# A change to a kernel

A Trainium2 kernel in raw Bass. Each change is traced through the code before it is run; then its result is given, and at the end why.

## The inputs

From the reference program:

~~~python
kernel_name = 'mk_cond_seq_d2_seqx_r4_11c476'
~~~

The reference program's inputs, by name, type and shape:

~~~text
x: float32 [64, 64, 256]
cond_1024: float32 [64, 256]
mask_BxSxSx11_ik0: int32 [64, 64, 64, 11]
L0_cond_W_self: float32 [256, 512]
L0_cond_b_self: float32 [256]
L0_cond_w_bias: float32 [11]
L0_cond_b_bias: float32 []
L0_cond_Wq: float32 [2, 256, 256]
L0_cond_bq: float32 [2, 256]
L0_cond_Wk: float32 [2, 256, 256]
L0_cond_bk: float32 [2, 256]
L0_cond_Wout: float32 [2, 16, 16, 256]
L0_cond_bout: float32 [2, 256]
L1_cond_Wqkv: float32 [256, 768]
L1_cond_bqkv: float32 [768]
L1_cond_Wproj: float32 [256, 256]
L1_cond_bproj: float32 [256]
L1_cond_W1: float32 [256, 1024]
L1_cond_b1: float32 [1024]
L1_cond_W2: float32 [1024, 256]
L1_cond_b2: float32 [256]
L1_cond_Wt: float32 [256, 1536]
L1_cond_bt: float32 [1536]
L1_cond_g1: float32 [256]
L1_cond_be1: float32 [256]
L1_cond_g2: float32 [256]
L1_cond_be2: float32 [256]
~~~

## The kernel

This version passes the check below. Parts that the changes do not touch are left out, as marked.

~~~python
from contextlib import ExitStack
import numpy as np
import concourse.bass as bass
import concourse.mybir as mybir
F32 = mybir.dt.float32
F32R = mybir.dt.float32r
I32 = mybir.dt.int32
ALU = mybir.AluOpType
ACT = mybir.ActivationFunctionType
AX = mybir.AxisListType
NB = 64
N = 64
T = NB * N
M = 20
L = 11
GB = 4
GT = GB * N
NG = NB // GB
NT = 2 * NG
NEG = -9000000000000000.0
EPS = 1e-05
VEC = {}
# ... lines 23 to 27 left out
NV = _at
ROWS = ("bself", "bo0", "bo1", "btg1", "bproj", "btg2", "b2")
HP = 32
VE = 4 * 17
TERMS = ((0, 0), (0, 1), (1, 0))
def build(nc, xT, x, adj, condT, wSx_in, wSq_in, wL0, wT, wA, wM1, wM2, vecs, rows, ident_in, out):
    def dram(name, shape):
        t = nc.dram_tensor(name, shape, F32)
        return t.ap() if hasattr(t, "ap") else t
# ... lines 37 to 39 left out
    with ctx:
        def sem(name):
            return ctx.enter_context(nc.semaphore(name))
        def sems(name, n):
            return [sem(f"{name}{i}") for i in range(n)]
        PS = ctx.enter_context(nc.psum_tensor("PS", [128, 8, 512], F32))
        def sb(name, shape, dt=F32, on=ctx):
            return on.enter_context(nc.sbuf_tensor(name, shape, dt))
# ... lines 48 to 52 left out
        X = sb("X", [128, NT, 256])
# ... lines 54 to 106 left out
                oTf = sb("oTf", [128, 2, GT], on=sa)
# ... lines 108 to 128 left out
        TP = Xw[:, 1536:2048].rearrange("p (c b) -> p c b", c=8)
# ... lines 130 to 141 left out
        s_th, s_K1, s_Q1, s_V1, s_S1, s_T1, s_O1, s_R1, s_pj, s_m1, s_m2 = (
            sem(n) for n in ("s_th", "s_K1", "s_Q1", "s_V1", "s_S1", "s_T1", "s_O1", "s_R1", "s_pj", "s_m1", "s_m2"))
        s_warm, s_setup, s_wql, s_bo, s_si, s_silu, s_tp, s_ab, s_gs, s_qs = (
            sem(n) for n in ("s_warm", "s_setup", "s_wql", "s_bo", "s_si", "s_silu", "s_tp", "s_ab", "s_gs", "s_qs"))
# ... lines 146 to 151 left out
        s_ce, s_q4, s_wqh, s_adf, s_sfT, s_v0, s_q0, s_p, s_pt, s_wah, s_w1h, s_w2h = (
            sem(n) for n in ("s_ce", "s_q4", "s_wqh", "s_adf", "s_sfT", "s_v0", "s_q0", "s_p", "s_pt", "s_wah", "s_w1h", "s_w2h"))
        s_hf, s_q1, s_v1, s_e1, s_pt1, s_ot, s_g = (
            sem(n) for n in ("s_hf", "s_q1", "s_v1", "s_e1", "s_pt1", "s_ot", "s_g"))
        s_half, s_sfh, s_sfl, s_zk, s_zv, s_vo, s_zk1, s_zv1, s_vo1, s_l1, s_sub, s_oa, s_us, s_u, s_wal, s_w1l, s_w2l = (
            sem(n) for n in ("s_half", "s_sfh", "s_sfl", "s_zk", "s_zv", "s_vo", "s_zk1", "s_zv1", "s_vo1", "s_l1", "s_sub", "s_oa", "s_us",
                             "s_u", "s_wal", "s_w1l", "s_w2l"))
        s_pw, s_hh, s_hl, s_xb, s_x2, s_oh, s_ol, s_xb2, s_x3 = (
            sem(n) for n in ("s_pw", "s_hh", "s_hl", "s_xb", "s_x2", "s_oh", "s_ol", "s_xb2", "s_x3"))
        def v(name, c=0, w=1):
            a = VEC[name][0] + c
            return vec[:, a:a + w]
        def spread(ap, n):
            return ap.unsqueeze(len(ap.shape)).to_broadcast([*ap.shape, n])
        xTv = xT.rearrange("(c p) t -> p c t", p=128)
        xv = x.rearrange("(t p) f -> p t f", p=128)
        outv = out.rearrange("(t p) f -> p t f", p=128)
        adjv = adj.rearrange("(i p) c -> p i c", p=128)
        block = ctx.enter_context(nc.Block())
        def values_bank(g):
            return 2 if g == NG - 1 else 3
        def bank(g, q):
            return (q if q < 2 else 2 + q) if g == 0 else 4 + (q + 2) % 4
        @block.sync
        def _(e):
            def load_x(g):
                e.dma_start(xs[g % 3][:, :, :], xTv[:, :, g * GT:(g + 1) * GT]).then_inc(d_x[g % 3], 16)
            def load_adj(g):
                e.dma_start(ad[:, :, :], adjv[:, 2 * g:2 * g + 2, :]).then_inc(d_ad, 16)
            def load_query(g):
                q4 = qb_mem[g * GB:(g + 1) * GB, :].rearrange("(i b) f -> b i f", b=2)
                for b in range(2):
                    e.dma_start(qbt[64 * b:64 * b + 64, :, :], q4[b].unsqueeze(0).to_broadcast([64, 2, 256])
                                ).then_inc(d_qb, 16)
            def load_gate(g):
                q4 = gate_mem[g * GB:(g + 1) * GB, 0:512].rearrange("(i b) f -> b i f", b=2)
                for b in range(2):
                    e.dma_start(gt[g % 2][64 * b:64 * b + 64, :, :], q4[b].unsqueeze(0).to_broadcast([64, 2, 512])
                                ).then_inc(d_gt[g % 2], 16)
            def load_gate_mlp(g):
                q4 = gate_mem[g * GB:(g + 1) * GB, 512:1024].rearrange("(i b) f -> b i f", b=2)
                for b in range(2):
                    e.dma_start(gtm[g % 2][64 * b:64 * b + 64, :, :], q4[b].unsqueeze(0).to_broadcast([64, 2, 512])
                                ).then_inc(d_gtm[g % 2], 16)
            def store(g):
                for t in (2 * g, 2 * g + 1):
                    e.wait_ge(s_x3, t + 1)
                    e.dma_start(outv[:, t, :], X[:, t, :]).then_inc(d_out, 16)
            def gat(s):
                if 1 <= s < NG - 2:
                    e.wait_ge(s_self, 2 * s)
                    load_x(s + 2)
                if 2 <= s < NG - 1:
                    e.wait_ge(s_sf, 2 * s + 2)
                    load_query(s + 1)
                if 2 <= s <= NG + 1:
                    g = s - 2
                    if g == 2:
                        e.wait_ge(s_bo, 2)
                    if g == 3:
                        e.wait_ge(s_ab, 8)
                    e.dma_start(X[:, 2 * g:2 * g + 2, :], xv[:, 2 * g:2 * g + 2, :]).then_inc(d_xt[g % 2], 16)
                if s == 1:
                    e.wait_ge(s_wql, 1)
                    e.dma_start(wAs, wA).then_inc(d_q, 16)
                if 1 <= s < NG:
                    e.wait_ge(s_adf, s)
                    load_adj(s)
                if 1 <= s <= NG:
                    g = s - 1
                    e.wait_ge(s_kr, g // 2 + 1)
                    if g >= 2:
                        e.wait_ge(s_S, 2 * (g - 1))
                    if g < 2:
                        e.wait_ge(s_zk, 2)
                    for k in range(8):
                        e.dma_start(Kd0[g % 2][16 * k:16 * k + 16, :, :, 20 * (k % 4):20 * (k % 4) + 20].rearrange(
                            "p c b m -> p (c b) m"), Kr[16 * k:16 * k + 16, g % 2, :, :].rearrange(
                                "p c (b m) -> p (c b) m", m=M)).then_inc(d_kd0[g % 2], 16)
                if s == 3:
                    e.wait_ge(s_gs, 2)
                    e.dma_start(gate_mem, gS).then_inc(d_gm, 16)
                if s == 5:
                    e.wait_ge(d_gm, 16)
            def att(s):
                if 1 <= s <= NG:
                    g = s - 1
                    e.wait_ge(s_k1, g + 1)
                    if g == 0:
                        e.wait_ge(s_zk1, 2)
                    for k in range(8):
                        e.dma_start(Kd1[g % 2][16 * k:16 * k + 16, :, :, 64 * (k % 2):64 * (k % 2) + 64].rearrange(
                            "p c b k -> p (c b) k"), k1[g % 2][16 * k:16 * k + 16, :, :].rearrange(
                                "p c (b k) -> p (c b) k", k=N)).then_inc(d_kd1[g % 2], 16)
                if s == 2:
                    e.wait_ge(s_x1, NT)
                    e.dma_start(wm1, wM1).then_inc(d_m1, 16)
                    e.dma_start(wm2, wM2).then_inc(d_m2, 16)
                    load_gate(0)
                    load_gate(1)
                if 5 <= s <= NG + 2:
                    e.wait_ge(s_x2, s - 4)
                    load_gate(s - 3)
                if s == 12:
                    load_gate_mlp(0)
                    load_gate_mlp(1)
            def mlp(s):
                if s <= NG:
                    e.wait_ge(s_x3, 2 * (s - 2))
                    load_gate_mlp(s - 1)
                store(s - 2)
# ... lines 263 to 297 left out
        def _(e):
            def turn(out, x):
                return e.transpose(out, x, ident[:, :])
            def product(out, weights, acts, n):
                for j in range(n):
                    for p, q in TERMS:
                        last = e.matmul(out, weights(p, j), acts(q, j), start=j == 0 and p + q == 0,
                                        stop=j == n - 1 and p == 1)
                return last
# ... lines 307 to 327 left out
            def all_query_parts():
                for j in range(2):
                    a = e.matmul(PS[0:64, 3, 0:256], cT[:, j, :], wSq[:, j, :], start=j == 0, stop=j == 1)
                a.then_inc(s_qbm, 1)
# ... lines 332 to 444 left out
            def gat(s):
                a = s - 2
                if s < NG:
                    features(s, 0)
                    features(s, 1)
                if s == 1:
                    all_query_parts()
                if 0 <= a < NG:
                    scores(a, 0)
                if 1 <= a <= NG:
                    outputs(a - 1, 1)
                if s % 2:
                    turn_features(s)
                if 1 <= s <= NG:
                    values(s - 1)
                if s % 2:
                    keys(s)
                if 0 <= a < NG:
                    scores(a, 1)
                if 1 <= s <= NG:
                    queries(s - 1, 0)
                if s % 2 == 0 and s < NG:
                    turn_features(s)
                if 0 <= a < NG:
                    weights_turned(a, 0)
                if 1 <= s <= NG:
                    queries(s - 1, 1)
                if 0 <= a < NG:
                    outputs(a, 0)
                    weights_turned(a, 1)
                if s == 1:
                    modulation()
            def turn_norm(n):
                e.wait_ge(s_xn, 2 * n + 2)
                if n:
                    e.wait_ge(s_hf, n)
                else:
                    e.wait_ge(s_v0, NG - 1)
                for i in range(2):
                    for c in range(2):
                        a = turn(PS[:, 3, c * GT + i * 128:c * GT + (i + 1) * 128], xn[n % 2][:, i, c * 128:(c + 1) * 128])
                a.then_inc(s_th, 1)
            def scores1(g, i):
                if i == 0:
                    e.wait_ge(s_q1, g + 1)
                    e.wait_ge(d_kd1[g % 2], 128 * (g // 2 + 1))
                    if g:
                        e.wait_ge(s_pt1, 2 * g)
                    else:
                        e.wait_ge(s_o, NT)
                else:
                    e.wait_ge(s_d1, 2 * g + 1)
                for c in range(2):
                    for b in range(2):
                        for r in range(4):
                            a = e.matmul(PS[64 * b:64 * b + 64, 4 + r, c * 128:(c + 1) * 128],
                                         q1[g % 2][32 * r:32 * r + 32, c, (2 * i + b) * N:(2 * i + b + 1) * N],
                                         Kd1[g % 2][32 * r:32 * r + 32, c, 2 * i + b, :], start=True, stop=True)
                a.then_inc(s_S1, 1)
            def keys1(g):
                e.wait_ge(s_hl, g + 1)
                if g == 0:
                    e.wait_ge(s_wal, 4)
                    e.wait_ge(s_q0, 2 * NG - 1)
                elif g >= 4:
                    e.wait_ge(s_y, g - 3)
                else:
                    e.wait_ge(s_k1, g)
                for c in range(2):
                    a = product(PS[:, 0, c * GT:(c + 1) * GT],
                                lambda p, j: wAr[:, p, j, 256 + c * 128:256 + (c + 1) * 128],
                                lambda p, j: h[g % 2][:, p, j, :], 2)
                a.then_inc(s_K1, 1)
            def queries1(g):
                if g >= 3:
                    e.wait_ge(s_ot, g - 2)
                elif g:
                    e.wait_ge(s_q1, g)
                else:
                    e.wait_ge(s_q0, 2 * NG)
                for c in range(2):
                    a = product(PS[:, 1, c * GT:(c + 1) * GT], lambda p, j: wAr[:, p, j, c * 128:(c + 1) * 128],
                                lambda p, j: h[g % 2][:, p, j, :], 2)
                a.then_inc(s_Q1, 1)
            def values1(g):
                if g == 0:
                    e.wait_ge(s_v0, NG)
                elif g >= 2:
                    e.wait_ge(s_o1, 2 * (g - 1))
                else:
                    e.wait_ge(s_v1, 1)
                for i in range(2):
                    a = product(PS[:, 2, i * 256:(i + 1) * 256], lambda p, j: h[g % 2][:, p, j, i * 128:(i + 1) * 128],
                                lambda q, j: wAr[:, q, j, 768:1024], 2)
                a.then_inc(s_V1, 1)
            def weights_turned1(g, i):
                t = 2 * g + i
                e.wait_ge(s_e1, t + 1)
                if i == 0:
                    e.wait_ge(s_d1, t + 2)
                p = E1[i][:, :, :].rearrange("p h k -> p (h k)")
                for k in range(8):
                    a = turn(PS[:, 4 + 2 * i + k // 4, k % 4 * 128:(k % 4 + 1) * 128], p[:, k * 128:(k + 1) * 128])
                a.then_inc(s_T1, 1)
            def outputs1(g, i):
                t = 2 * g + i
                e.wait_ge(s_pt1, t + 1)
                if i == 0 and g < NG - 1:
                    e.wait_ge(s_v1, g + 2)
                else:
                    e.wait_ge(s_o1, t)
                for p in range(8):
                    for b in range(2):
                        a = e.matmul(PS[64 * b:64 * b + 64, 2, 34 * p:34 * p + 34], PT1[i][:, p, 64 * b:64 * b + 64],
                                     Vd1[g % 2][:, 2 * i + b, p, :], start=True, stop=True)
                a.then_inc(s_O1, 1)
            def turn_outputs(g):
                e.wait_ge(s_o1, 2 * g + 2)
                if g < NG - 2:
                    e.wait_ge(s_q1, g + 3)
                elif g == NG - 2:
                    e.wait_ge(s_g, 4)
                else:
                    e.wait_ge(s_ot, g)
                for i in range(2):
                    for c in range(2):
                        a = turn(PS[:, 1, c * GT + i * 128:c * GT + (i + 1) * 128], o1[i][:, c * 128:(c + 1) * 128])
                a.then_inc(s_R1, 1)
            def projection(g):
                e.wait_ge(s_ol, g + 1)
                if g < NG - 3:
                    e.wait_ge(s_k1, g + 4)
                elif g == NG - 3:
                    e.wait_ge(s_g, 2)
                elif g == NG - 2:
                    e.wait_ge(s_y, g)
                else:
                    e.wait_ge(s_y2, 1)
                for i in range(2):
                    for j in range(2):
                        for p, q in TERMS:
                            a = e.matmul(PS[:, 0, i * 256:(i + 1) * 256], oT[:, q, j, i * 128:(i + 1) * 128],
                                         wAr[:, p, j, 512:768], start=j == 0 and p + q == 0, stop=j == 1 and p == 1)
                a.then_inc(s_pj, 1)
            def att(s):
                a = s - 2
                scores1(a, 0)
                outputs1(a - 1, 0)
                if s > 3:
                    turn_norm(s)
                keys1(s - 1)
                scores1(a, 1)
                outputs1(a - 1, 1)
                queries1(s - 1)
                weights_turned1(a, 0)
                values1(s - 1)
                weights_turned1(a, 1)
                if a >= 2:
                    projection(a - 2)
                turn_outputs(a - 1)
            def hidden(g, q):
                if q == 0:
                    e.wait_ge(s_hl, NG + g + 1)
                    if g == 0:
                        e.wait_ge(s_w1l, 4)
                k = bank(g, q)
                if g:
                    if g == 1 and q < 2:
                        e.wait_ge(s_pt1, NT)
                    else:
                        e.wait_ge(s_g, 8 * (g - 1) + 2 * q + 2)
                elif q == 0:
                    e.wait_ge(s_y, NG - 3)
                elif q == 1:
                    e.wait_ge(s_ot, NG - 2)
                else:
                    e.wait_ge(s_pt1, NT - 1)
                for c in range(2):
                    m = 2 * q + c
                    a = product(PS[:, k, c * GT:(c + 1) * GT], lambda p, j: w1r[:, p, j, m * 128:(m + 1) * 128],
                                lambda p, j: h[g % 2][:, p, j, :], 2)
                a.then_inc(s_m1, 1)
            def second(g, i):
                if g == 0:
                    e.wait_ge(s_w2l, 4)
                e.wait_ge(s_gl, 4 * (g + 1))
                if g < 2 and i == 0:
                    e.wait_ge(s_y, NG - 1 + g)
                elif g < 1:
                    e.wait_ge(s_ot, NG)
                else:
                    e.wait_ge(s_y2, 2 * (g - 1) + i + 1)
                for j in range(8):
                    for p, q in TERMS:
                        a = e.matmul(PS[:, i, 0:256], g2[g % 2][:, q, j, i * 128:(i + 1) * 128], w2r[:, p, j, :],
                                     start=j == 0 and p + q == 0, stop=j == 7 and p == 1)
                a.then_inc(s_m2, 1)
# ... lines 642 to 661 left out
            for s in range(1, NG):
                gat(s)
            turn_norm(0)
            gat(NG)
            turn_norm(1)
            keys1(0)
            queries1(0)
            scores(NG - 1, 0)
            values1(0)
            outputs(NG - 2, 1)
            scores(NG - 1, 1)
            weights_turned(NG - 1, 0)
            turn_norm(2)
            keys1(1)
            outputs(NG - 1, 0)
            weights_turned(NG - 1, 1)
            queries1(1)
            outputs(NG - 1, 1)
            turn_norm(3)
            scores1(0, 0)
            values1(1)
            scores1(0, 1)
            weights_turned1(0, 0)
            weights_turned1(0, 1)
            for s in range(3, NG + 1):
                att(s)
            scores1(NG - 1, 0)
            outputs1(NG - 2, 0)
            hidden(0, 0)
            scores1(NG - 1, 1)
            outputs1(NG - 2, 1)
            hidden(0, 1)
            turn_norm(NG + 1)
            weights_turned1(NG - 1, 0)
            weights_turned1(NG - 1, 1)
            projection(NG - 3)
            turn_outputs(NG - 2)
            hidden(0, 2)
            hidden(0, 3)
            outputs1(NG - 1, 0)
            hidden(1, 0)
            outputs1(NG - 1, 1)
            turn_norm(NG + 2)
            hidden(1, 1)
            projection(NG - 2)
            hidden(1, 2)
            turn_outputs(NG - 1)
            hidden(1, 3)
            second(0, 0)
            turn_norm(NG + 3)
            second(0, 1)
            hidden(2, 0)
            hidden(2, 1)
            projection(NG - 1)
            hidden(2, 2)
            second(1, 0)
            hidden(2, 3)
            second(1, 1)
            turn_norm(NG + 4)
            hidden(3, 0)
            hidden(3, 1)
            second(2, 0)
            hidden(3, 2)
            hidden(3, 3)
            second(2, 1)
            for s in range(5, NG + 2):
                mlp(s)
        @block.vector
        def _(e):
            def features(g, i):
# ... lines 732 to 741 left out
                e.scalar_tensor_tensor(out=sft[g % 4][:, i, :], in0=qbt[:, i, :] if g >= 2 else qbs[:, g, i, :], scalar=nz[i][:, :],
                                       in1=PS[:, i, 0:256], op0=ALU.mult, op1=ALU.add).then_inc(s_sf, 1)
            def soften(g, i):
                t = 2 * g + i
                t3 = t0[i][:, :, :, 0:M]
                e.wait_ge(s_S, t + 1)
                e.wait_ge(s_bias, t + 1)
                e.tensor_tensor(t3, PS[:, 4:6, :].rearrange("p r (d x) -> p (r d) x", d=2)[:, :, 0:160].rearrange(
                    "p k (h m) -> p k h m", m=M), bias[g % 2][i][:, :, :].rearrange("p r (d m) -> p (r d) m", d=2)
                    .unsqueeze(2).to_broadcast([128, 4, 8, M]), ALU.add).then_inc(s_sb, 1)
                e.wait_ge(s_sb, t + 1)
                e.tensor_reduce(mx0[i][:, :], t3.rearrange("p k h m -> p (k h) m"), AX.X, ALU.max).then_inc(s_mx, 1)
            def weigh(g, i):
                t = 2 * g + i
                acc = PS[:, 4 + 2 * i:6 + 2 * i, 0:272].rearrange("p r (h e) -> p r h e", e=17)
                e.wait_ge(s_O, t + 1)
                e.reciprocal(rec0[i][:, :, :], acc[:, :, :, 16]).then_inc(s_rec, 1)
                e.wait_ge(s_rec, t + 1)
                e.tensor_tensor(o0[i][:, :, :, :].rearrange("p r d (h e) -> p r (d h) e", e=16), acc[:, :, :, 0:16],
                                spread(rec0[i][:, :, :], 16), ALU.mult).then_inc(s_o, 1)
            def rectify(g, i):
                t = 2 * g + i
                e.wait_ge(s_u, t + 1)
                e.wait_ge(d_xt[g % 2], 16 * (g // 2 + 1))
                e.scalar_tensor_tensor(out=X[:, t, :], in0=u0[i][:, :], scalar=0.0, in1=X[:, t, :], op0=ALU.max,
                                       op1=ALU.add).then_inc(s_x1, 1)
# ... lines 768 to 819 left out
            def output_biases():
                e.tensor_tensor(boB[:, :], boB[:, :], boT[:, 0:256], ALU.add).then_inc(s_bo, 1)
                e.wait_ge(s_bo, 1)
                e.tensor_tensor(boB[:, :], boB[:, :], boT[:, 256:512], ALU.add).then_inc(s_bo, 1)
            def prepare():
                e.wait_ge(d_vec, 16)
                e.tensor_scalar(bqs[:, 0:4], v("bq0", 0, 4), 0.25, None, ALU.mult).then_inc(s_setup, 1)
                e.tensor_scalar(bqs[:, 4:6], v("bqkv", 0, 2), 0.25, None, ALU.mult).then_inc(s_setup, 1)
                e.wait_ge(s_ce, 1)
                e.tensor_scalar(cE, cE, 1.0, None, ALU.add).then_inc(s_si, 1)
# ... lines 830 to 834 left out
            def gat(s):
                a = s - 2
                if s < NG:
                    features(s, 0)
                    features(s, 1)
                if s == 1:
                    e.wait_ge(s_qbm, 1)
                    e.tensor_copy(qS, PS[0:64, 3, 0:256]).then_inc(s_qs, 1)
                    e.wait_ge(s_wqh, 1)
                    e.tensor_tensor(wqr[:, 1, :, :], wqs, wqr[:, 0, :, :], ALU.subtract).then_inc(s_wql, 1)
                    prepare()
                if 0 <= a < NG:
                    soften(a, 0)
                if 1 <= a <= NG:
                    weigh(a - 1, 1)
                if s == 3 or s == 5:
                    scales((s - 3) // 2)
                if s == 7:
                    statistics(0)
                if s == 9:
                    normalize(0)
                if s == 11:
                    statistics(1)
                if s == 13:
                    normalize(1)
                    e.wait_ge(s_zv1, 2)
                    for o in range(2):
                        for i in range(2):
                            q = e.memset(Vd1[i][64 * o:64 * o + 64, :, :, 17 * o + 16:17 * o + 17], 1.0)
                        q.then_inc(s_vo1, 1)
                if s == 15:
                    statistics(2)
                if s < NG and s % 2:
                    keys(s)
                if 1 <= a <= NG:
                    rectify(a - 1, 0)
                if 0 <= a < NG:
                    soften(a, 1)
                if 1 <= s <= NG:
                    labels(s - 1)
                if s == 2:
                    output_biases()
                if 0 <= a < NG:
                    weigh(a, 0)
                if 1 <= a <= NG:
                    rectify(a - 1, 1)
                if s == 1:
                    modulation()
            def statistics(n):
                g = n % NG
                for i in range(2):
                    if n < NG:
                        e.wait_ge(s_x1, 2 * g + i + 1)
                    else:
                        e.wait_ge(s_x2, g + 1)
                    e.bn_stats(st[i][:, :], X[:, 2 * g + i, :]).then_inc(s_bs, 1)
                for i in range(2):
                    e.wait_ge(s_bs, 2 * n + i + 1)
                    e.bn_aggr(mv[n % 2][:, i, :], st[i][:, :]).then_inc(s_ba, 1)
                e.wait_ge(s_ba, 2 * n + 2)
                e.tensor_scalar(mv[n % 2][:, :, 1], mv[n % 2][:, :, 1], EPS, None, ALU.add).then_inc(s_be, 1)
            def normalize(n):
                e.wait_ge(s_pw, n + 1)
                if n >= 2:
                    e.wait_ge(s_th, n - 1)
                for i in range(2):
                    e.tensor_scalar(xn[n % 2][:, i, :], X[:, 2 * (n % NG) + i, :], mv[n % 2][:, i, 0:1], rs[n % 2][:, i:i + 1],
                                    ALU.subtract, ALU.mult).then_inc(s_xn, 1)
            def scores_of():
                return PS[:, 4:8, 0:256].rearrange("p r (h k) -> p r h k", k=N)
            def by_row_tile(x):
                return x[:, :].rearrange("p (r h) -> p r h", r=4)
            def maximum(g, i):
                e.wait_ge(s_S1, 2 * g + i + 1)
                e.tensor_reduce(by_row_tile(mx1[i]), scores_of(), AX.X, ALU.max).then_inc(s_m1x, 1)
            def difference(g, i):
                e.wait_ge(s_m1x, 2 * g + i + 1)
                e.tensor_tensor(E1[i][:, :, :].rearrange("p (r h) k -> p r h k", r=4), scores_of(), spread(by_row_tile(mx1[i]), N),
                                ALU.subtract).then_inc(s_d1, 1)
            def keys1(g):
                e.wait_ge(s_K1, g + 1)
                if g >= 2:
                    e.wait_ge(d_kd1[g % 2], 128 * (g // 2))
                e.tensor_tensor(k1[g % 2][:, :, :], PS[:, 0, :].rearrange("p (c t) -> p c t", c=2),
                                spread(v("bqkv", 2, 2), GT), ALU.add).then_inc(s_k1, 1)
            def weigh1(g, i):
                t = 2 * g + i
                acc = PS[:, 2, 0:272].rearrange("p (h e) -> p h e", e=17)
                e.wait_ge(s_O1, t + 1)
                e.reciprocal(rec1[i][:, :], acc[:, :, 16]).then_inc(s_rc1, 1)
                e.wait_ge(s_rc1, t + 1)
                e.tensor_tensor(o1[i][:, :].rearrange("p (h e) -> p h e", e=16), acc[:, :, 0:16],
                                spread(rec1[i][:, :], 16), ALU.mult).then_inc(s_o1, 1)
            def gate(g):
                e.wait_ge(s_pj, g + 1)
                e.wait_ge(d_gt[g % 2], 32 * (g // 2 + 1))
                if g:
                    e.wait_ge(s_x2, g)
                e.tensor_tensor(y1[:, :, :], PS[:, 0, :].rearrange("p (i f) -> p i f", i=2), gt[g % 2][:, :, 0:256],
                                ALU.mult).then_inc(s_y, 1)
            def att(s):
                a = s - 2
                maximum(a, 0)
                difference(a, 0)
                weigh1(a - 1, 0)
                keys1(s - 1)
                maximum(a, 1)
                difference(a, 1)
                weigh1(a - 1, 1)
                statistics(s + 1)
                normalize(s + 1)
                if a >= 2:
                    gate(a - 2)
            def split_hidden(g, q):
                n = 4 * g + q
                if n == 0:
                    e.wait_ge(s_w2l, 4)
                e.wait_ge(s_g, 2 * n + 2)
                if g >= 2:
                    e.wait_ge(s_m2, 2 * (g - 1))
                elif g:
                    e.wait_ge(s_S1, NT)
                at = g2[g % 2]
                e.tensor_copy(at[:, 0, 2 * q:2 * q + 2, :], g32[q % 2][:, :, :]).then_inc(s_gh, 1)
                e.wait_ge(s_gh, n + 1)
                e.tensor_tensor(at[:, 1, 2 * q:2 * q + 2, :], g32[q % 2][:, :, :], at[:, 0, 2 * q:2 * q + 2, :],
                                ALU.subtract).then_inc(s_gl, 1)
# ... lines 962 to 973 left out
            def mlp(s):
                if 1 <= s <= NG:
                    split_hidden(s - 1, 0)
                    split_hidden(s - 1, 1)
                if s < NG - 1:
                    statistics(NG + s + 1)
                if s >= 2:
                    gate2(s - 2, 0)
                if 1 <= s <= NG:
                    split_hidden(s - 1, 2)
                if s < NG - 1:
                    normalize(NG + s + 1)
                if 1 <= s <= NG:
                    split_hidden(s - 1, 3)
                if s >= 2:
                    gate2(s - 2, 1)
            e.memset(t0[0][:, 0, 0:4, :], 0.0).then_inc(s_warm, 1)
            e.memset(t0[0][:, 0, 4:8, :], 0.0)
            e.memset(t0[0][:, 1:4, :, :], 0.0).then_inc(s_setup, 1)
            e.memset(t0[1][:, :, :, :], 0.0).then_inc(s_setup, 1)
            e.wait_ge(s_zv, 2)
            for r in range(4):
                for i in range(2):
                    a = e.memset(Vd0[i][HP * r:HP * r + M, :, :, 17 * r + 16:17 * r + 17], 1.0)
                a.then_inc(s_vo, 1)
            gat(0)
            for s in range(1, NG + 1):
                gat(s)
            keys1(0)
            statistics(3)
            soften(NG - 1, 0)
            weigh(NG - 2, 1)
            normalize(2)
            soften(NG - 1, 1)
            normalize(3)
            rectify(NG - 2, 0)
            keys1(1)
            weigh(NG - 1, 0)
            rectify(NG - 2, 1)
            weigh(NG - 1, 1)
            rectify(NG - 1, 0)
            maximum(0, 0)
            difference(0, 0)
            rectify(NG - 1, 1)
            maximum(0, 1)
            difference(0, 1)
            for s in range(3, NG + 1):
                att(s)
            maximum(NG - 1, 0)
            difference(NG - 1, 0)
            weigh1(NG - 2, 0)
            split_hidden(0, 0)
            maximum(NG - 1, 1)
            difference(NG - 1, 1)
            weigh1(NG - 2, 1)
            split_hidden(0, 1)
            statistics(NG + 2)
            gate(NG - 3)
            normalize(NG + 2)
            split_hidden(0, 2)
            split_hidden(0, 3)
            weigh1(NG - 1, 0)
            statistics(NG + 3)
            split_hidden(1, 0)
            weigh1(NG - 1, 1)
            normalize(NG + 3)
            split_hidden(1, 1)
            gate(NG - 2)
            split_hidden(1, 2)
            split_hidden(1, 3)
            statistics(NG + 4)
            gate2(0, 0)
            split_hidden(2, 0)
            gate2(0, 1)
            split_hidden(2, 1)
            gate(NG - 1)
            normalize(NG + 4)
            split_hidden(2, 2)
            gate2(1, 0)
            split_hidden(2, 3)
            statistics(NG + 5)
            gate2(1, 1)
            split_hidden(3, 0)
            split_hidden(3, 1)
            normalize(NG + 5)
            gate2(2, 0)
            split_hidden(3, 2)
            split_hidden(3, 3)
            gate2(2, 1)
            for s in range(5, NG + 2):
                mlp(s)
        @block.scalar
        def _(e):
            def exps(g, i):
                t3 = t0[i][:, :, :, 0:M].rearrange("p k h m -> p (k h) m")
                e.wait_ge(s_sub, 2 * g + i + 1)
                e.activation(t3, t3, ACT.Exp).then_inc(s_p, 1)
# ... lines 1071 to 1088 left out
            def weights_turned(g, i):
                for r in range(2):
                    e.wait_ge(s_T, 4 * g + 2 * i + r + 1)
                    e.activation(PT0[i][:, r, :], PS[:, 6 + r, :], ACT.Copy).then_inc(s_pt, 1)
# ... lines 1093 to 1099 left out
            def labels(g):
                e.wait_ge(d_ad, 16 * (g + 1))
                if g:
                    e.wait_ge(s_l1, 2 * g)
                    e.wait_ge(s_l3, 2 * g)
                e.activation(adf[:, :, :], ad[:, :, :], ACT.Copy).then_inc(s_adf, 1)
            def gat(s):
                a = s - 2
                if 2 <= s < NG:
                    labels(s - 1)
                if s < NG and s % 2:
                    features(s)
                if s == 1:
                    labels(0)
                if 0 <= a < NG:
                    exps(a, 0)
                if 1 <= s <= NG:
                    values(s - 1)
                    if s % 2:
                        queries(s - 1, 0)
                if 0 <= a < NG:
                    weights_turned(a, 0)
                    exps(a, 1)
                if s % 2 == 0:
                    if s:
                        queries(s - 1, 0)
                    if s < NG:
                        features(s)
                if 1 <= s <= NG:
                    queries(s - 1, 1)
                if 0 <= a < NG:
                    weights_turned(a, 1)
                if s == NG - 1:
                    labels(s)
                if s % 2 == 0 and 2 <= s < 10:
                    k = s // 2 - 1
                    if k == 0:
                        e.wait_ge(d_q, 16)
                    e.activation(wAr[:, 0, :, k * 256:(k + 1) * 256], wAs[:, :, k * 256:(k + 1) * 256], ACT.Copy
                                 ).then_inc(s_wah, 1)
            def modulate(n):
                A, B = (mA1, mB1) if n < NG else (mA2, mB2)
                g = n % NG
                e.wait_ge(s_th, n + 1)
                if n == 0:
                    e.wait_ge(s_ab, 8)
                for c in range(2):
                    for b in range(GB):
                        k = g * GB + b
                        a = e.activation(hf[n % 2][:, c, b * N:(b + 1) * N], PS[:, 3, c * GT + b * N:c * GT + (b + 1) * N],
                                         ACT.Identity, bias=B[:, c, k:k + 1], scale=A[:, c, k:k + 1])
                a.then_inc(s_hf, 1)
            def exps1(g, i):
                e.wait_ge(s_d1, 2 * g + i + 1)
                e.activation(E1[i][:, :, :], E1[i][:, :, :], ACT.Exp).then_inc(s_e1, 1)
            def queries1(g):
                e.wait_ge(s_Q1, g + 1)
                for c in range(2):
                    a = e.activation(q1[g % 2][:, c, :], PS[:, 1, c * GT:(c + 1) * GT], ACT.Identity,
                                     bias=bqs[:, 4 + c:5 + c], scale=0.25)
                a.then_inc(s_q1, 1)
            def values1(g):
                e.wait_ge(s_V1, g + 1)
                if g == 0:
                    e.wait_ge(s_vo1, 2)
                for o in range(2):
                    for b in range(2):
                        a = e.activation(
                            Vd1[g % 2][64 * o:64 * o + 64, b:4:2, :, 17 * o:17 * o + 16],
                            PS[64 * b:64 * b + 64, 2, :].rearrange("p (i x) -> p i x", i=2)[:, :, 128 * o:128 * o + 128]
                            .rearrange("p i (k e) -> p i k e", e=16), ACT.Copy)
                a.then_inc(s_v1, 1)
            def weights_turned1(g, i):
                e.wait_ge(s_T1, 2 * g + i + 1)
                e.activation(PT1[i][:, :, :], PS[:, 4 + 2 * i:6 + 2 * i, :].rearrange("p r (k t) -> p (r k) t", t=128), ACT.Copy
                             ).then_inc(s_pt1, 1)
            def outputs1(g):
                e.wait_ge(s_R1, g + 1)
                for c in range(2):
                    a = e.activation(oTf[:, c, :], PS[:, 1, c * GT:(c + 1) * GT], ACT.Identity, bias=v("bqkv", 4 + c))
                a.then_inc(s_ot, 1)
            def att(s):
                a = s - 2
                modulate(s)
                exps1(a, 0)
                exps1(a, 1)
                queries1(s - 1)
                weights_turned1(a, 0)
                weights_turned1(a, 1)
                values1(s - 1)
                outputs1(a - 1)
                if 4 <= s < 8:
                    k = s - 4
                    if k == 0:
                        e.wait_ge(d_m1, 16)
                    e.activation(w1r[:, 0, :, k * 256:(k + 1) * 256], wm1[:, :, k * 256:(k + 1) * 256], ACT.Copy
                                 ).then_inc(s_w1h, 1)
                if 9 <= s < 13:
                    k = s - 9
                    if k == 0:
                        e.wait_ge(d_m2, 16)
                    e.activation(w2r[:, 0, 2 * k:2 * k + 2, :], wm2[:, 2 * k:2 * k + 2, :], ACT.Copy).then_inc(s_w2h, 1)
            def gelus(g, q):
                n = 4 * g + q
                e.wait_ge(s_m1, n + 1)
                if n >= 2:
                    e.wait_ge(s_gl, n - 1)
                for c in range(2):
                    e.activation(g32[q % 2][:, c, :], PS[:, bank(g, q), c * GT:(c + 1) * GT], ACT.Gelu,
                                 bias=v("b1", 2 * q + c)).then_inc(s_g, 1)
            def mlp(s):
                if s < NG:
                    modulate(NG + s)
                if 1 <= s <= NG:
                    for q in range(4):
                        gelus(s - 1, q)
            e.wait_ge(d_c, 16)
            e.activation(cE, cT, ACT.Exp, scale=-1.0).then_inc(s_ce, 1)
# ... lines 1218 to 1224 left out
            for s in range(1, NG):
                gat(s)
            modulate(0)
            gat(NG)
            modulate(1)
            queries1(0)
            values1(0)
            exps(NG - 1, 0)
            weights_turned(NG - 1, 0)
            exps(NG - 1, 1)
            weights_turned(NG - 1, 1)
            modulate(2)
            queries1(1)
            exps1(0, 0)
            values1(1)
            exps1(0, 1)
            weights_turned1(0, 0)
            weights_turned1(0, 1)
            for s in range(3, NG + 1):
                att(s)
            exps1(NG - 1, 0)
            gelus(0, 0)
            exps1(NG - 1, 1)
            gelus(0, 1)
            weights_turned1(NG - 1, 0)
            weights_turned1(NG - 1, 1)
            modulate(NG + 1)
            outputs1(NG - 2)
            gelus(0, 2)
            gelus(0, 3)
            gelus(1, 0)
            modulate(NG + 2)
            gelus(1, 1)
            gelus(1, 2)
            outputs1(NG - 1)
            gelus(1, 3)
            modulate(NG + 3)
            for q in range(4):
                gelus(2, q)
            modulate(NG + 4)
            for q in range(4):
                gelus(3, q)
            for s in range(5, NG + 2):
                mlp(s)
        @block.gpsimd
        def _(e):
# ... lines 1271 to 1287 left out
            def difference(g, i):
                t3 = t0[i][:, :, :, 0:M].rearrange("p k h m -> p (k h) m")
                e.wait_ge(s_mx, 2 * g + i + 1)
                e.tensor_tensor(t3, t3, spread(mx0[i][:, :], M), ALU.subtract).then_inc(s_sub, 1)
            def gather(g, i):
                t = 2 * g + i
                u = u0[i][:, :].rearrange("p (c r x) -> p r c x", c=2, r=2)
                o = o0[i][:, :, :, :].rearrange("p r d (c x) -> p r d c x", c=2)
                e.wait_ge(s_o, t + 1)
                if t >= 2:
                    e.wait_ge(s_x1, t - 1)
                e.tensor_tensor(u, o[:, :, 0, :, :], o[:, :, 1, :, :], ALU.add).then_inc(s_oa, 1)
                e.wait_ge(s_oa, t + 1)
                e.tensor_tensor(u0[i][:, :], u0[i][:, :], sft[g % 4][:, i, :], ALU.add).then_inc(s_us, 1)
                if t == 0:
                    e.wait_ge(s_bo, 2)
                e.wait_ge(s_us, t + 1)
                e.tensor_tensor(u0[i][:, :], u0[i][:, :], boB[:, :], ALU.add).then_inc(s_u, 1)
            def gat(s):
                a = s - 2
                if 0 <= a < NG:
                    difference(a, 0)
                if 1 <= s <= NG:
                    label_products(s - 1)
                if s % 2 and 3 <= s < 11:
                    k = (s - 3) // 2
                    e.wait_ge(s_wah, k + 1)
                    e.tensor_tensor(wAr[:, 1, :, k * 256:(k + 1) * 256], wAs[:, :, k * 256:(k + 1) * 256],
                                    wAr[:, 0, :, k * 256:(k + 1) * 256], ALU.subtract).then_inc(s_wal, 1)
                if s == NG:
                    halves(0)
                if s == 11:
                    e.wait_ge(s_wal, 4)
                    for i in range(2):
                        e.memset(Vd1[i], 0.0).then_inc(s_zv1, 1)
                if 0 <= a < NG:
                    difference(a, 1)
                if s == 7 or s == 11 or s == 15:
                    root((s - 7) // 4)
                if 1 <= a <= NG:
                    gather(a - 1, 1)
                if s < NG:
                    feature_halves(s)
                if 0 <= a < NG:
                    gather(a, 0)
            def root(n):
                e.wait_ge(s_be, n + 1)
                e.tensor_tensor(rs[n % 2][:, :], mv[n % 2][:, :, 1], half[:, :], ALU.pow).then_inc(s_pw, 1)
            def halves(n):
                e.wait_ge(s_hf, n + 1)
                e.tensor_copy(h[n % 2][:, 0, :, :], hf[n % 2][:, :, :]).then_inc(s_hh, 1)
                e.wait_ge(s_hh, n + 1)
                e.tensor_tensor(h[n % 2][:, 1, :, :], hf[n % 2][:, :, :], h[n % 2][:, 0, :, :], ALU.subtract).then_inc(s_hl, 1)
            def output_halves(g):
                e.wait_ge(s_ot, g + 1)
                e.tensor_copy(oT[:, 0, :, :], oTf[:, :, :]).then_inc(s_oh, 1)
                e.wait_ge(s_oh, g + 1)
                e.tensor_tensor(oT[:, 1, :, :], oTf[:, :, :], oT[:, 0, :, :], ALU.subtract).then_inc(s_ol, 1)
            def bias(g):
                e.wait_ge(d_gt[g % 2], 32 * (g // 2 + 1))
                e.wait_ge(s_xn, 2 * g + 2)
                e.tensor_tensor(X[:, 2 * g:2 * g + 2, :], X[:, 2 * g:2 * g + 2, :], gt[g % 2][:, :, 256:512], ALU.add
                                ).then_inc(s_xb, 1)
            def residual(g):
                e.wait_ge(s_xb, g + 1)
                e.wait_ge(s_y, g + 1)
                e.tensor_tensor(X[:, 2 * g:2 * g + 2, :], X[:, 2 * g:2 * g + 2, :], y1[:, :, :], ALU.add
                                ).then_inc(s_x2, 1)
            def att(s):
                a = s - 2
                halves(s)
                if 2 <= a <= NG + 1:
                    bias(a - 2)
                root(s + 1)
                if 2 <= a <= NG + 1:
                    residual(a - 2)
                if 1 <= a <= NG:
                    output_halves(a - 1)
                if 4 <= s < 8:
                    k = s - 4
                    e.wait_ge(s_w1h, k + 1)
                    e.tensor_tensor(w1r[:, 1, :, k * 256:(k + 1) * 256], wm1[:, :, k * 256:(k + 1) * 256],
                                    w1r[:, 0, :, k * 256:(k + 1) * 256], ALU.subtract).then_inc(s_w1l, 1)
                if 9 <= s < 13:
                    k = s - 9
                    e.wait_ge(s_w2h, k + 1)
                    e.tensor_tensor(w2r[:, 1, 2 * k:2 * k + 2, :], wm2[:, 2 * k:2 * k + 2, :], w2r[:, 0, 2 * k:2 * k + 2, :],
                                    ALU.subtract).then_inc(s_w2l, 1)
            def bias2(g):
                for i in range(2):
                    t = 2 * g + i
                    e.wait_ge(d_gtm[g % 2], 32 * (g // 2 + 1))
                    e.wait_ge(s_xn, NT + 2 * g + 2)
                    e.tensor_tensor(X[:, t, :], X[:, t, :], gtm[g % 2][:, i, 256:512], ALU.add).then_inc(s_xb2, 1)
# ... lines 1382 to 1388 left out
            def mlp(s):
                if s < NG:
                    halves(NG + s)
                bias2(s - 2)
                if s < NG - 1:
                    root(NG + s + 1)
                residual2(s - 2)
# ... lines 1396 to 1403 left out
            for s in range(NG + 1):
                gat(s)
            halves(1)
            root(3)
            difference(NG - 1, 0)
            gather(NG - 2, 1)
            difference(NG - 1, 1)
            gather(NG - 1, 0)
            halves(2)
            gather(NG - 1, 1)
            for s in range(3, NG + 1):
                att(s)
            bias(NG - 3)
            root(NG + 2)
            residual(NG - 3)
            halves(NG + 1)
            output_halves(NG - 2)
            bias(NG - 2)
            root(NG + 3)
            halves(NG + 2)
            residual(NG - 2)
            output_halves(NG - 1)
            root(NG + 4)
            bias2(0)
            halves(NG + 3)
            residual2(0)
            bias(NG - 1)
            residual(NG - 1)
            root(NG + 5)
            bias2(1)
            residual2(1)
            halves(NG + 4)
            bias2(2)
            residual2(2)
            for s in range(5, NG + 2):
                mlp(s)
def kernel(**inputs):
# ... lines 1441 to 1443 left out
    def chunks(w):
        return np.ascontiguousarray(w.reshape(-1, 128, w.shape[1]).transpose(1, 0, 2))
    def column(b):
        return b.reshape(-1, 128).T
    def heads(w):
        return w.reshape(-1, 4, 2, 2, 16).transpose(0, 2, 1, 3, 4).reshape(-1, 256)
    x = a["x"].reshape(T, 256)
    adj = a["mask_BxSxSx11_ik0"]
# ... lines 1452 to 1458 left out
    Wqkv, bqkv, bt = a["L1_cond_Wqkv"], a["L1_cond_bqkv"], a["L1_cond_bt"]
# ... lines 1460 to 1480 left out
    args = [nc.dram_tensor(k, w.shape, mybir.dt.from_np(w.dtype), kind="ExternalInput").ap() for k, w in arrays.items()]
    out = nc.dram_tensor("out_0", (T, 256), F32, kind="ExternalOutput").ap()
# ... lines 1483 to 1486 left out
~~~

## The check

Each version is built for the chip and then run in the instruction-level simulator with its race detector on. The run must end, and the outputs must be finite and agree with the reference within bounds. A version can fail by a data race, a semaphore race, a deadlock, NaN or inf, wrong values, a read of memory that it has not written, or a refusal by the build. The simulator fills memory that was never written with NaN and refuses most reads of bytes that still belong to an earlier tile.

## Change 1, to the kernel above

~~~diff
--- before.py
+++ after.py
@@ -170,6 +170,8 @@
         block = ctx.enter_context(nc.Block())
         def values_bank(g):
             return 2 if g == NG - 1 else 3
+        def turned_outputs_bank(g):
+            return 3 if g == NG - 2 else 1
         def bank(g, q):
             return (q if q < 2 else 2 + q) if g == 0 else 4 + (q + 2) % 4
         @block.sync
@@ -478,6 +480,8 @@
                 e.wait_ge(s_xn, 2 * n + 2)
                 if n:
                     e.wait_ge(s_hf, n)
+                    if n == NG + 2:
+                        e.wait_ge(s_ot, NG - 1)
                 else:
                     e.wait_ge(s_v0, NG - 1)
                 for i in range(2):
@@ -563,12 +567,12 @@
                 if g < NG - 2:
                     e.wait_ge(s_q1, g + 3)
                 elif g == NG - 2:
+                    e.wait_ge(s_hf, NG + 2)
+                else:
                     e.wait_ge(s_g, 4)
-                else:
-                    e.wait_ge(s_ot, g)
                 for i in range(2):
                     for c in range(2):
-                        a = turn(PS[:, 1, c * GT + i * 128:c * GT + (i + 1) * 128], o1[i][:, c * 128:(c + 1) * 128])
+                        a = turn(PS[:, turned_outputs_bank(g), c * GT + i * 128:c * GT + (i + 1) * 128], o1[i][:, c * 128:(c + 1) * 128])
                 a.then_inc(s_R1, 1)
             def projection(g):
                 e.wait_ge(s_ol, g + 1)
@@ -595,10 +599,14 @@
                 keys1(s - 1)
                 scores1(a, 1)
                 outputs1(a - 1, 1)
-                queries1(s - 1)
+                if s == 3:
+                    values1(2)
+                else:
+                    queries1(s - 1)
                 weights_turned1(a, 0)
-                values1(s - 1)
                 weights_turned1(a, 1)
+                if s > 3:
+                    values1(s - 1)
                 if a >= 2:
                     projection(a - 2)
                 turn_outputs(a - 1)
@@ -681,32 +689,33 @@
             scores1(0, 0)
             values1(1)
             scores1(0, 1)
+            queries1(2)
             weights_turned1(0, 0)
             weights_turned1(0, 1)
             for s in range(3, NG + 1):
                 att(s)
             scores1(NG - 1, 0)
             outputs1(NG - 2, 0)
+            turn_norm(NG + 1)
             hidden(0, 0)
             scores1(NG - 1, 1)
             outputs1(NG - 2, 1)
             hidden(0, 1)
-            turn_norm(NG + 1)
             weights_turned1(NG - 1, 0)
             weights_turned1(NG - 1, 1)
-            projection(NG - 3)
             turn_outputs(NG - 2)
             hidden(0, 2)
             hidden(0, 3)
             outputs1(NG - 1, 0)
             hidden(1, 0)
+            projection(NG - 3)
             outputs1(NG - 1, 1)
+            hidden(1, 1)
             turn_norm(NG + 2)
-            hidden(1, 1)
+            hidden(1, 2)
             projection(NG - 2)
-            hidden(1, 2)
+            hidden(1, 3)
             turn_outputs(NG - 1)
-            hidden(1, 3)
             second(0, 0)
             turn_norm(NG + 3)
             second(0, 1)
@@ -1000,8 +1009,8 @@
             for s in range(1, NG + 1):
                 gat(s)
             keys1(0)
+            soften(NG - 1, 0)
             statistics(3)
-            soften(NG - 1, 0)
             weigh(NG - 2, 1)
             normalize(2)
             soften(NG - 1, 1)
@@ -1022,23 +1031,23 @@
             maximum(NG - 1, 0)
             difference(NG - 1, 0)
             weigh1(NG - 2, 0)
-            split_hidden(0, 0)
             maximum(NG - 1, 1)
             difference(NG - 1, 1)
             weigh1(NG - 2, 1)
+            statistics(NG + 2)
+            normalize(NG + 2)
+            split_hidden(0, 0)
+            weigh1(NG - 1, 0)
             split_hidden(0, 1)
-            statistics(NG + 2)
             gate(NG - 3)
-            normalize(NG + 2)
             split_hidden(0, 2)
+            weigh1(NG - 1, 1)
             split_hidden(0, 3)
-            weigh1(NG - 1, 0)
             statistics(NG + 3)
             split_hidden(1, 0)
-            weigh1(NG - 1, 1)
+            gate(NG - 2)
             normalize(NG + 3)
             split_hidden(1, 1)
-            gate(NG - 2)
             split_hidden(1, 2)
             split_hidden(1, 3)
             statistics(NG + 4)
@@ -1175,17 +1184,20 @@
                              ).then_inc(s_pt1, 1)
             def outputs1(g):
                 e.wait_ge(s_R1, g + 1)
+                if g:
+                    e.wait_ge(s_ol, g)
                 for c in range(2):
-                    a = e.activation(oTf[:, c, :], PS[:, 1, c * GT:(c + 1) * GT], ACT.Identity, bias=v("bqkv", 4 + c))
+                    a = e.activation(oTf[:, c, :], PS[:, turned_outputs_bank(g), c * GT:(c + 1) * GT], ACT.Identity, bias=v("bqkv", 4 + c))
                 a.then_inc(s_ot, 1)
             def att(s):
                 a = s - 2
                 modulate(s)
                 exps1(a, 0)
                 exps1(a, 1)
-                queries1(s - 1)
                 weights_turned1(a, 0)
                 weights_turned1(a, 1)
+                if s > 3:
+                    queries1(s - 1)
                 values1(s - 1)
                 outputs1(a - 1)
                 if 4 <= s < 8:
@@ -1238,20 +1250,19 @@
             exps1(0, 0)
             values1(1)
             exps1(0, 1)
+            queries1(2)
             weights_turned1(0, 0)
             weights_turned1(0, 1)
             for s in range(3, NG + 1):
                 att(s)
+            modulate(NG + 1)
             exps1(NG - 1, 0)
-            gelus(0, 0)
             exps1(NG - 1, 1)
-            gelus(0, 1)
             weights_turned1(NG - 1, 0)
             weights_turned1(NG - 1, 1)
-            modulate(NG + 1)
             outputs1(NG - 2)
-            gelus(0, 2)
-            gelus(0, 3)
+            for q in range(4):
+                gelus(0, q)
             gelus(1, 0)
             modulate(NG + 2)
             gelus(1, 1)
@@ -1340,6 +1351,8 @@
                 e.tensor_tensor(h[n % 2][:, 1, :, :], hf[n % 2][:, :, :], h[n % 2][:, 0, :, :], ALU.subtract).then_inc(s_hl, 1)
             def output_halves(g):
                 e.wait_ge(s_ot, g + 1)
+                if g:
+                    e.wait_ge(s_pj, g)
                 e.tensor_copy(oT[:, 0, :, :], oTf[:, :, :]).then_inc(s_oh, 1)
                 e.wait_ge(s_oh, g + 1)
                 e.tensor_tensor(oT[:, 1, :, :], oTf[:, :, :], oT[:, 0, :, :], ALU.subtract).then_inc(s_ol, 1)
@@ -1413,11 +1426,11 @@
             gather(NG - 1, 1)
             for s in range(3, NG + 1):
                 att(s)
+            halves(NG + 1)
             bias(NG - 3)
             root(NG + 2)
+            output_halves(NG - 2)
             residual(NG - 3)
-            halves(NG + 1)
-            output_halves(NG - 2)
             bias(NG - 2)
             root(NG + 3)
             halves(NG + 2)
~~~

### Trace

1. Hunks in order, with NG = 16 and NT = 32.
 - A new helper `turned_outputs_bank(g)` gives PSUM bank 3 for g = 14 and bank 1 otherwise.
 - `turn_norm` gains `s_ot >= 15` at n = 18 (bank 3).
 - `turn_outputs`: g = 14 waits `s_hf >= 18`, g = 15 waits `s_g >= 4`. The `s_ot >= g` wait goes.
 - Tensor `att`: at s = 3 `queries1` is dropped and `values1(2)` takes its place. For s > 3 `values1` moves behind both `weights_turned1` calls (bank 2, `h`).
 - Tensor prologue and tail: `queries1(2)` now sits between `scores1(0, 1)` and `weights_turned1(0, 0)` (bank 1, `h[0]`). The tail is reordered.
 - Vector: `soften(15, 0)` and `statistics(3)` swap, and the tail is reordered.
 - Scalar: `outputs1` gains `s_ol >= g` and the new bank; `queries1` moves in `att` and in the prologue; the tail is reordered.
 - GpSimd: `output_halves` gains `s_pj >= g` (`oT`). The tail moves `halves(17)` and `output_halves(14)` earlier.

2. Bank 3 for g = 14. `turn_norm(17)` fills bank 3 and `modulate(17)` reads it, raising `s_hf` to 18. `turn_outputs(14)` waits for 18. Scalar `outputs1(14)` then reads bank 3 and raises `s_ot` to 15, for which `turn_norm(18)` waits. Writer and reader pick the bank by the same helper. Both handovers are closed by `e.wait_ge(s_hf, NG + 2)` and `e.wait_ge(s_ot, NG - 1)`.

3. Bank 1 for g = 15. `hidden(0, 1)` writes bank(0, 1) = 1 after `s_ot >= 14`. `gelus(0, 1)` raises `s_g` to 4, and `turn_outputs(15)` waits for that. `second(0, 1)` then waits `s_ot >= 16`. Dropping `s_ot >= 15` there costs nothing, since g = 14 no longer uses bank 1.

4. `values1` in `att`, bank 2. At s = 3, g = 2, it waits `s_o1 >= 2`; `outputs1(0, 1)` is issued before it, and Vector `weigh1(0, 1)` reaches 2. At s = 9, g = 8: `s_o1 >= 14`, which `weigh1(6, 1)` gives. At s = 16, g = 15: `s_o1 >= 28`, from `weigh1(13, 1)`. The reads of `h[(s-1) % 2]` still precede `turn_norm(s + 1)` on the TensorE queue, and `halves(s + 1)` depends on that turn. The Trainium skill's tensor engine page says matmuls start and complete in program order, so the overwrite of `h` is ordered.

5. Does the moved `queries1(2)` have its input? Its printed body for g = 2 takes `elif g: e.wait_ge(s_q1, g)`, so it waits only `s_q1 >= 2`. That frees bank 1. It then reads `h[g % 2]` = `h[0]`, both halves, through `product`. The data must come from GpSimd `halves(2)`: `tensor_copy(h[0][:, 0...])`, then `tensor_tensor(h[0][:, 1...])` raising `s_hl` to 3. In the old order `att(3)` ran `keys1(2)` first, and its `e.wait_ge(s_hl, g + 1)` is the wait for 3. `keys1(2)` is still in `att(3)`, now after `queries1(2)`.

6. Is there an earlier wait that implies `s_hl >= 3`? The Tensor queue before the new call:
 - `keys1(1)`: `s_hl >= 2`, only `halves(1)`.
 - `turn_norm(3)`: `s_xn >= 8`, `s_hf >= 3`. `s_hf` 3 is `modulate(2)`, the input of `halves(2)`, not its result. `s_xn` 8 is `normalize(3)`, which needs `root(3)`; GpSimd issues `root(3)` well before `halves(2)`.
 - `scores1(0, 0)`: `s_q1 >= 1`, `d_kd1[0] >= 128`, `s_o >= 32`. The copy into Kd1 waits `s_k1 >= 1` and `s_zk1 >= 2`. `s_o` 32 is `weigh(15, 1)`, which needs `exps(15, 1)` and so GpSimd `difference(15, 1)`, again before `halves(2)`.
 - `values1(1)`: `s_v1 >= 1`.
 - `scores1(0, 1)`: `s_d1 >= 1`, Vector `difference(0, 0)`.
 - `queries1(2)`: `s_q1 >= 2`, Scalar `queries1(1)`, which waits `s_Q1 >= 2`.

7. The `s_d1` path needs care. Vector runs `rectify(15, 0)`, `maximum(0, 0)`, `difference(0, 0)`, `rectify(15, 1)`. `rectify(15, 0)` has t = 30 and waits `s_u >= 31`, which is GpSimd `gather(15, 0)`. GpSimd order is `gather(15, 0)`, `halves(2)`, `gather(15, 1)`. So `s_d1` = 1 proves only work in front of `halves(2)`. The wait that would cover it is `s_u >= 32` in `rectify(15, 1)`, and that stands behind `difference(0, 0)`. It reaches Tensor through `s_d1 >= 2` in `weights_turned1(0, 0)`, one call after `queries1(2)`.

8. Could a left-out line supply the order? `halves(2)` depends on `modulate(2)` and so on Tensor `turn_norm(2)`. A Tensor wait for its result must lie between `turn_norm(2)` and `queries1(2)`. The call list there is printed. The bodies `scores`, `outputs` and `weights_turned` are partly left out, but they are unchanged layer-0 work. Their printed partners (`exps`, `weigh`, `difference`) take nothing from `halves(2)`. Bank reuse in `queries1` is ordered, while the write of `h[0]` against its read is not. In time, `halves(2)` may well finish first, since Vector does two large operations meanwhile, but no semaphore says so.

9. Tail, deadlock question. Could `output_halves(14)`, with `s_pj >= 14`, cycle with `projection(13)`? That projection needs `s_ol >= 14` (`output_halves(13)`), `s_g >= 2`, and, ahead of it on Tensor, `hidden(1, 0)` with `s_hl >= 18`. `halves(17)` is now first in the GpSimd tail. `gelus(1, 0)` needs `s_gl >= 3`, so `split_hidden(0, 2)`, behind `gate(13)`, which needs `projection(13)`; `projection(13)` does not need `gelus(1, 0)`. `outputs1(15, 0)` needs `s_o1 >= 30`, from `weigh1(14, 1)`, earlier on Vector. No cycle.

10. `output_halves(15)` waits `s_pj >= 15`. `projection(14)` needs `s_ol >= 15` and `s_y >= 14`. `turn_norm(18)` before it needs `s_xn >= 38`, from `normalize(18)`, with `root(18)` ahead of `output_halves(14)`. `root(19)` and `normalize(19)` come after `residual(13)`, for which `gate(13)` already ran. `halves(18)` needs `modulate(18)`, reached once `s_gl` is 3. `gate(14)` needs only `projection(14)`. The tail runs through.

11. Scalar and GpSimd additions. `outputs1(g)` overwrites `oTf` after `s_ol >= g`, and `output_halves(g)` overwrites `oT` after `s_pj >= g`. At g = 1 both want 1, produced by `output_halves(0)` and by `projection(0)` in Tensor `att(4)`. Tensor issues `turn_outputs(1)` in that step after `projection(0)`, so nothing blocks. The `soften`/`statistics` swap touches disjoint buffers.

12. Weighing. The tail and new bank use are covered by waits. The early `queries1(2)` reads `h[0]` with no ordering after GpSimd's `halves(2)`, on every schedule, because its only `s_hl` cover was `keys1(2)`. The run should get that far without a deadlock. The forecast is a report from the race detector on `h[0]`, GpSimd write against TensorE read. On a chip, stale values would be a possibility, if timing were unlucky.

Verdict before the run: it fails with a data race (chance of passing: 5 in 100).

### Result

The version failed with a data race.

~~~text
RaceCondition: Single-core race (core 0)
READ(h0) without proper synchronization with prior op WRITE(h0) which is Pool instruction #216, but this READ is only synchronized with Pool instructions through #215.
Prior Instruction I-11838 :  PL TensorCopy wait:S[s_hf]>=3 out=[dt.float32r@h0_set:[[1024, 128], [1, 512]]] in=[dt.float32@hf0_set:[[512, 128], [1, 512]]]  update:S[s_hh]++1
Current Instruction I-3623 :  PE Matmult wait:S[s_q1]>=2 out=[dt.float32@PS_set+512:[[4096, 128], [1, 256]]] in=[dt.float32r@h0_set:[[1024, 128], [1, 256]], dt.float32r@wAr_set:[[4096, 128], [1, 128]]] start_tensor_calc=True stop_tensor_calc=False tile_size=(128, 128) tile_position=(0, 0) 
~~~

## Trying a fix

Steps 5 to 8 found this: Pool #216 is the `TensorCopy` of `halves(2)`, and the read of `h0` after `s_q1` >= 2 is `queries1(2)`. It needs `s_hl` >= 3; a wait inside `queries1`, as `keys1` has, covers both halves and every call.

~~~diff
--- before.py
+++ after.py
@@ -521,4 +521,5 @@
                 a.then_inc(s_K1, 1)
             def queries1(g):
+                e.wait_ge(s_hl, g + 1)
                 if g >= 3:
                     e.wait_ge(s_ot, g - 2)
~~~

The wait puts both writes of `h[0]` before the matmuls. `halves(2)` needs `modulate(2)` and GpSimd `gather(15, 0)`, neither of which needs `queries1(2)`, so no cycle arises. Elsewhere `keys1(g)` has already waited for the same count. The printed tail closes its bank, `oT`, `oTf` and `g32` handovers. The remaining risk is a fault hidden so far, likely through left-out buffer placement that the reordered tail touches. Chance of passing: 87 in 100.

The patched version passed the check.

The run confirms that `e.wait_ge(s_hl, g + 1)` cures the fault; the patched version was not run on a chip. The wait adds no order at the other calls, where `keys1(g)` already waits for that count. At g = 2 it gives up only the overlap of the matmuls with `halves(2)`. The same wait in front of the prologue's `queries1(2)` would do. The reordered tail was not tested alone.

## Why change 1 failed

The deciding rule, that engines are ordered only by semaphores, is in the Trainium skill's architecture page. Before the change, `keys1(2)` stood in front of `queries1(2)` in `att(3)`, and its wait on `s_hl` protected both reads of `h[0]`. A chip can be harmed: TensorE may read old or half-replaced `h[0]`. Whether timing would hide it is not run.

The trace in hindsight. The forecast was right, and steps 5 to 7 decided it. One remark in step 10 is false: `gate(14)` does not need only `projection(14)`, since `gate` also waits for its gate load on `d_gt` and for `s_x2 >= 14`, which `residual(13)` raises. The step's conclusion that the tail runs through is not changed by it.

Step 8 rested partly on the left-out lines of `scores`, `outputs` and `weights_turned`; the message settles that they give no order. Its remark that `halves(2)` may finish first is a guess about time that no run shows.

The tail and the new bank use, in steps 2, 3, 9 and 10, still stand in the patched version, which passed, so the check found no fault there. No second fault showed.

To carry over. When a call is moved ahead of a sibling that reads the same buffer, check whether only the sibling waited for the data. A wait that frees the output bank does not show that the input has been written.
